# A change to a kernel

A Trainium2 kernel in Tile. Each change is traced through the code before it is run; then its result is given, and at the end why.

## The inputs

From the reference program:

~~~python
kernel_name = 'mk_adaln_d1_jaxref_r4_ba4b26'
_drawn_inputs = setup_inputs
def setup_inputs(seed: int=0):
    np.random.seed(seed)
    _w = jnp.asarray
    def _L0_attn_setup():
        import jax, jax.numpy as jnp
        import numpy as np
        NUM_HEADS = 16
        key = jax.random.key(seed)
        k1, k2, k3, k4 = jax.random.split(key, 4)
        B, N, D = (4, 512, 256)
        inputs = jax.random.normal(k1, (B, N, D), dtype=jnp.float32)
        w_in = jax.random.normal(k2, (3 * D, D), dtype=jnp.float32) * D ** (-0.5)
        w_out = jax.random.normal(k3, (D, D), dtype=jnp.float32) * D ** (-0.5)
        b_out = jax.random.normal(k4, (D,), dtype=jnp.float32) * 0.02
        return {'inputs': inputs, 'w_in': w_in, 'w_out': w_out, 'b_out': b_out}
    _L0_attn_in = _L0_attn_setup()
    def _L0_ffn_setup():
        import jax, jax.numpy as jnp
        import numpy as np
        DIM = 256
        def _reference_tuple_inner(x, W_r, W_k, W_v, mu_r, mu_k):
            B, T, C = x.shape
            x_prev = jnp.concatenate([jnp.zeros((B, 1, C), x.dtype), x[:, :-1, :]], axis=1)
            xr = mu_r * x + (1.0 - mu_r) * x_prev
            xk = mu_k * x + (1.0 - mu_k) * x_prev
            r = jax.nn.sigmoid(jnp.einsum('btc,dc->btd', xr, W_r))
            k = jnp.einsum('btc,dc->btd', xk, W_k)
            k_act = jnp.square(jax.nn.relu(k))
            out = r * jnp.einsum('btc,dc->btd', k_act, W_v)
            new_state = x[:, -1, :]
            return (out, new_state)
        key = jax.random.key(seed)
        ks = jax.random.split(key, 6)
        B, T, C = (8, 512, DIM)
        x = jax.random.normal(ks[0], (B, T, C), dtype=jnp.float32)
        s = 1.0 / np.sqrt(C)
        W_r = jax.random.uniform(ks[1], (C, C), jnp.float32, -s, s)
        W_k = jax.random.uniform(ks[2], (C, C), jnp.float32, -s, s)
        W_v = jax.random.uniform(ks[3], (C, C), jnp.float32, -s, s)
        mu_r = jax.random.uniform(ks[4], (C,), jnp.float32)
        mu_k = jax.random.uniform(ks[5], (C,), jnp.float32)
        return {'x': x, 'W_r': W_r, 'W_k': W_k, 'W_v': W_v, 'mu_r': mu_r, 'mu_k': mu_k}
    _L0_ffn_in = _L0_ffn_setup()
    _L0_c = _w((lambda *s: np.random.randn(*s).astype(np.float32) * 0.05)(8, 256))
    _L0_wmod = _w((lambda *s: np.random.randn(*s).astype(np.float32) * 0.05)(256, 6 * 256) * 256 ** (-0.5))
    _d = {'L0_attn_inputs': _L0_attn_in['inputs'], 'L0_attn_w_in': _L0_attn_in['w_in'], 'L0_attn_w_out': _L0_attn_in['w_out'], 'L0_attn_b_out': _L0_attn_in['b_out'], 'L0_ffn_W_r': _L0_ffn_in['W_r'], 'L0_ffn_W_k': _L0_ffn_in['W_k'], 'L0_ffn_W_v': _L0_ffn_in['W_v'], 'L0_ffn_mu_r': _L0_ffn_in['mu_r'], 'L0_ffn_mu_k': _L0_ffn_in['mu_k'], 'L0_c': _L0_c, 'L0_wmod': _L0_wmod}
    _x0 = _d['L0_attn_inputs']
    _d['L0_attn_inputs'] = jax.random.normal(jax.random.fold_in(jax.random.key(seed), 1), (8, 1024, 256), dtype=_x0.dtype)
    del _x0
    return _d
def setup_inputs(seed=0):
    import zlib
    import numpy as np
    out = dict(_drawn_inputs(seed))
    spreads = {}
    factors = {'L0_attn_b_out': 25.454,
     'L0_ffn_W_r': 8.0,
     'L0_ffn_W_k': 3.02,
     'L0_ffn_W_v': 2.769,
     'L0_ffn_mu_r': 8.0,
     'L0_ffn_mu_k': 5.006}
    for name, (base, spread) in spreads.items():
        noise = np.random.default_rng([zlib.crc32(name.encode()), seed]).standard_normal(out[name].shape)
        drawn = base * np.exp(spread * noise) if base else spread * noise
        out[name] = jnp.asarray(drawn.astype(out[name].dtype))
    for name, factor in factors.items():
        out[name] = (out[name] * factor).astype(out[name].dtype)
    return out
~~~

## The kernel

This version passes the check below. Parts that the changes do not touch are left out, as marked.

~~~python
from contextlib import ExitStack
import concourse.bass as bass
import concourse.tile as tile
from concourse import mybir
from concourse.masks import make_identity
from concourse._compat import with_exitstack
F32 = mybir.dt.float32
AF = mybir.ActivationFunctionType
ALU = mybir.AluOpType
AX = mybir.AxisListType
PSUM = bass.MemoryType.PSUM
P = 128
B, N, D = 8, 1024, 256
H, HD = 16, 16
DC = D // P
CW = 512
NC = N // CW
NT = CW // P
HG = 4
NG = H // HG
ST = 32
SP = 8
EPS = 1e-5
SCALE = HD**-0.5
MASKED = -1e30
VW = H * (HD + 1) + ST - HD - 1
KEPT = 4
DIAGONAL = [(0,), (1,), (2, 3)]
STEPS = (
    [(0, i, True) for i in DIAGONAL]
    + [(1, (i,), False) for i in range(NT)]
    + [(1, i, True) for i in DIAGONAL]
)
FIRST, WHOLE, LAST = range(3), range(3, 7), range(7, 10)
LAG = len(STEPS)
GROUP_ENDS = {2: (0, 1, 2), 4: (3, 4), 6: (5, 6), 9: (7, 8, 9)}
@with_exitstack
def adaln_block(
    ctx: ExitStack,
    tc: tile.TileContext,
    x: bass.AP,
    wqk: bass.AP,
    wv: bass.AP,
    wo: bass.AP,
# ... lines 45 to 53 left out
):
    nc = tc.nc
    const = ctx.enter_context(tc.tile_pool(name="const", bufs=1))
    sb = ctx.enter_context(tc.tile_pool(name="sb", bufs=1))
    dram = ctx.enter_context(tc.tile_pool(name="dram", bufs=1, space=bass.MemoryType.DRAM))
    ps_t = ctx.enter_context(tc.tile_pool(name="ps_t", bufs=4, space=PSUM))
    ps_s = ctx.enter_context(tc.tile_pool(name="ps_s", bufs=2, space=PSUM))
    def bank(name):
        return ps_t.tile([P, CW], F32, tag="t", name=name)
    issued = {}
    strict = [False]
    class InOrder:
        def __init__(self, engine, always=False):
            self.engine, self.always = engine, always
        def __getattr__(self, name):
            f = getattr(self.engine, name)
            def g(*args, **kwargs):
                made = f(*args, **kwargs)
                if self.always or strict[0]:
                    before = issued.get(id(self))
                    if before:
                        tc.add_manual_dep(
                            made.ins,
                            before.name,
                            mybir.DependencyInfo(
                                mybir.DependencyClass.NoSync, mybir.DependencyReason.DATA
                            ),
                            reason="in order",
                        )
                    issued[id(self)] = made.ins
                return made
            return g
    pe, dve, act = InOrder(nc.tensor, True), InOrder(nc.vector), InOrder(nc.scalar)
    pool, sync = InOrder(nc.gpsimd), InOrder(nc.sync)
    clock = [-1]
    due = []
    def later(f, steps=1, urgent=False):
        if strict[0]:
            due.append((clock[0] + steps, not urgent, f))
        else:
            f()
    def transfers():
        some = sorted((d for d in due if d[0] <= clock[0]), key=lambda d: d[1])
        due[:] = [d for d in due if d[0] > clock[0]]
        for _, _, f in some:
            f()
    A = {(b, c): {} for b in range(B) for c in range(NC)}
    G = [dict() for _ in range(B)]
    U = [dict() for _ in range(B * NG)]
    def tokens(ap, b, c):
        return ap[b, c * CW : (c + 1) * CW, :].rearrange("(t p) d -> p t d", p=P)
    def load_xa(b, c):
        place = dict(tag="xb", bufs=3) if (b, c) == (0, 1) else dict(tag="xa")
        A[b, c]["xa"] = sb.tile([P, NT, D], F32, name=f"xa{b}_{c}", **place)
        sync.dma_start(A[b, c]["xa"], tokens(x, b, c))
    load_xa(0, 0)
    def load(ap, cols, name):
        t = const.tile([P, DC, cols], F32, tag=name, name=name)
        sync.dma_start(t, ap.rearrange("(c p) e -> p c e", p=P))
        return t
    scT = load(cT, B, "scT")
    wm = []
    for n, k in enumerate((0, 1, 3, 4)):
        wm.append(sb.tile([P, DC, D], F32, tag="w", bufs=8, name=f"wm{n}"))
        if n < 2:
            sync.dma_start(
                wm[n], wmod[:, k * D : (k + 1) * D].rearrange("(c p) e -> p c e", p=P)
            )
    padded = []
    for c in range(DC):
        padded.append(
            sb.tile([P, 2 * H, ST], F32, tag="mix", bufs=2, name=f"padded{c}")
        )
        sync.dma_start(
            padded[c], wqk[c * P : (c + 1) * P, :].rearrange("p (h e) -> p h e", e=ST)
        )
    load_xa(0, 1)
    for n, k in ((2, 3), (3, 4)):
        sync.dma_start(
            wm[n], wmod[:, k * D : (k + 1) * D].rearrange("(c p) e -> p c e", p=P)
        )
    wqk_sb = const.tile([P, DC, 2 * D], F32, tag="wqk_sb", name="wqk_sb")
    wv_sb = load(wv, D, "wv_sb")
    wgate = const.tile([P, DC, 2, D], F32, tag="wgate", name="wgate")
    for n, k in enumerate((2, 5)):
        sync.dma_start(
            wgate[:, :, n, :],
            wmod[:, k * D : (k + 1) * D].rearrange("(c p) e -> p c e", p=P),
# ... lines 142 to 146 left out
    mus = const.tile([P, 2, DC], F32, tag="mus", name="mus")
    for n, mu in enumerate((mu_r, mu_k)):
        sync.dma_start(mus[:, n, :], mu.rearrange("(c p) -> p c", p=P))
    b_bc = const.tile([P, D], F32, tag="b_bc", name="b_bc")
    sync.dma_start(b_bc, b_out.partition_broadcast(P))
    ident = const.tile([P, P], F32, tag="ident", name="ident")
    make_identity(nc, ident)
    m_half = const.tile([P, NT], F32, tag="m_half", name="m_half")
    pool.memset(m_half, -0.5)
    q_of, k_of = [], []
    for u in range(KEPT):
        q_of.append(const.tile([P, N], F32, tag=f"q{u}", name=f"q{u}"))
        k_of.append(const.tile([P, N], F32, tag=f"k{u}", name=f"k{u}"))
    zero = const.tile([P, 1], F32, tag="zero", name="zero")
    one = const.tile([P, 1], F32, tag="one", name="one")
    pool.memset(zero, 0.0)
    pool.memset(one, 1.0)
    def clear_strips(u, engine=None):
        if engine is None:
            act.copy(q_of[u], zero.to_broadcast([P, N]))
            act.copy(k_of[u], one.to_broadcast([P, N]))
        else:
            engine.memset(q_of[u], 0.0)
            engine.memset(k_of[u], 1.0)
    v_of = []
    for n in range(2 * NC):
        v_of.append(const.tile([P, NT, VW], F32, tag=f"v{n}", name=f"v{n}"))
    padded_of = [
        [
            [
                dram.tile([NC, 2 * HG, ST, CW], F32, tag=f"pad{m}{n}{half}", name=f"pad{m}{n}{half}")
                for half in range(2)
            ]
# ... lines 180 to 183 left out
    def clear_dram(m, half):
        for n, of in enumerate((q_of[3], k_of[3])):
            for c in range(NC):
                sync.dma_start(padded_of[m][n][half][c, :, HD:, :], of[:, :CW])
    def clear_v(n):
        to = v_of[n].rearrange("p t e -> p (t e)")
        act.copy(to, one.to_broadcast([P, NT * VW]))
    def strips(t):
        return t.rearrange("(j s) n -> j s n", s=ST)
    def row_of(t):
        return strips(t)[:, HD, :]
    def v_tile(b, i):
        return v_of[(b * NC + i // NT) % (2 * NC)][:, i % NT]
    modT = const.tile([P, 4, DC, B], F32, tag="modT", name="modT")
    sg = const.tile([P, DC, B], F32, tag="sg", name="sg")
    act.activation(sg, scT, AF.Tanh, scale=0.5)
    dve.tensor_scalar(sg, sg, 1.0, 0.5, ALU.add, ALU.mult)
    dve.tensor_mul(scT, scT, sg)
    def modulation(n0):
        pm = bank(f"pm{n0}")
        for n in (n0, n0 + 1):
            for f in range(DC):
                at = ((n - n0) * DC + f) * B
                for c in range(DC):
                    pe.matmul(
                        pm[:, at : at + B],
                        wm[n][:, c, f * P : (f + 1) * P],
                        scT[:, c, :],
                        start=(c == 0),
                        stop=(c == DC - 1),
                    )
        dve.tensor_copy(
            modT[:, n0 : n0 + 2].rearrange("p k f b -> p (k f b)"), pm[:, : 2 * DC * B]
        )
        dve.tensor_scalar_add(modT[:, n0 + 1], modT[:, n0 + 1], 1.0)
    SHIFT_A, SCALE_A, SHIFT_B, SCALE_B = range(4)
    gates_of = dram.tile([B, 2 * D], F32, tag="gates", name="gates")
    def gates():
        pg = bank("pg")
        for c in range(DC):
            pe.matmul(
                pg[:B, :],
                scT[:, c, :],
                wgate[:, c].rearrange("p n e -> p (n e)"),
                start=(c == 0),
                stop=(c == DC - 1),
            )
        both = sb.tile([B, 2, 2 * D], F32, tag="h", bufs=2, name="gates")
        sign, gate = both[:, 0, :], both[:, 1, :]
        act.activation(gate, pg[:B, :], AF.Abs)
        dve.tensor_scalar(sign, pg[:B, :], 0.0, 2.0, ALU.is_ge, ALU.mult)
        dve.tensor_scalar_max(gate, gate, 0.25)
        dve.scalar_tensor_tensor(gate, sign, -1.0, gate, ALU.add, ALU.mult)
        dve.tensor_scalar_mul(gate[:, D:], gate[:, D:], 0.5)
        later(lambda: sync.dma_start(gates_of, gate))
    def rows_of_gates(b):
        G[b]["gates"] = sb.tile([P, 2 * D], F32, tag="gates", name=f"gates{b}")
        sync.dma_start(G[b]["gates"], gates_of[b, :].partition_broadcast(P))
    def fold(b, n):
        gate = G[b]["gates"]
        name, of = (("wo", wo_sb), ("wv", wfv_sb))[n]
        G[b][name] = sb.tile([P, DC, D], F32, tag=f"{name}b", bufs=2, name=f"{name}b{b}")
        for c in range(DC):
            pool.tensor_mul(G[b][name][:, c, :], of[:, c, :], gate[:, n * D : (n + 1) * D])
        if n == 0:
            G[b]["bias"] = sb.tile([P, D], F32, tag="biasb", bufs=2, name=f"biasb{b}")
            pool.tensor_mul(G[b]["bias"], b_bc, gate[:, :D])
    def statistics(xt, S, tag, half):
        if half == 0:
            S["st"] = sb.tile([P, NT, 6], F32, tag="st", bufs=2, name=f"st{tag}")
            S["mv"] = sb.tile([P, NT, 2], F32, tag="mv", bufs=2, name=f"mv{tag}")
            S["rs"] = sb.tile([P, NT], F32, tag="rs", bufs=2, name=f"rs{tag}")
            S["away"] = sb.tile([P, NT], F32, tag="away", bufs=2, name=f"away{tag}")
        st, mv, rs = S["st"], S["mv"], S["rs"]
        for t in (2 * half, 2 * half + 1):
            dve.bn_stats(st[:, t, :], xt[:, t, :])
            dve.bn_aggr(mv[:, t, :], st[:, t, :])
        of = slice(2 * half, 2 * half + 2)
        dve.tensor_scalar_add(rs[:, of], mv[:, of, 1], EPS)
        pool.tensor_tensor(rs[:, of], rs[:, of], m_half[:, of], ALU.pow)
        away = S["away"][:, of]
        pool.tensor_mul(away, mv[:, of, 0], rs[:, of])
        pool.tensor_scalar_mul(away, away, -1.0)
    def normalise(xt, S, tag, half):
        if half == 0:
            S["h"] = sb.tile([P, NT, D], F32, tag="h", bufs=2, name=f"h{tag}")
        h, mv, rs = S["h"], S["mv"], S["rs"]
        for t in (2 * half, 2 * half + 1):
            if strict[0]:
                act.activation(
                    h[:, t, :],
                    xt[:, t, :],
                    AF.Identity,
                    bias=S["away"][:, t : t + 1],
                    scale=rs[:, t : t + 1],
                )
            else:
                dve.tensor_scalar(
                    h[:, t, :],
# ... lines 283 to 285 left out
                    ALU.subtract,
                    ALU.mult,
                )
    def transposed(h, to, b, d, shift, scale, name):
        pt = bank(name)
        for t in range(NT):
            pe.transpose(
                pt[:, t * P : (t + 1) * P], h[:, t, d * P : (d + 1) * P], ident
            )
        act.activation(
            to,
            pt,
            AF.Identity,
            bias=modT[:, shift, d, b : b + 1],
            scale=modT[:, scale, d, b : b + 1],
        )
    def rows(to, lhs, rhs, ts):
        for n, t in enumerate(ts):
            for d in range(DC):
                pe.matmul(
                    to[:, n * D : (n + 1) * D],
                    lhs[:, d, t * P : (t + 1) * P],
                    rhs[:, d, :],
                    start=(d == 0),
                    stop=(d == DC - 1),
                )
    def prep(b, c):
        S = A[b, c]
        def stats(half):
            statistics(S["xa"], S, f"a{b}_{c}", half)
        def norm(half):
            normalise(S["xa"], S, f"a{b}_{c}", half)
            if half == 0:
                return
            nxt = b * NC + c + 1
            if 1 < nxt < B * NC:
                later(lambda: load_xa(nxt // NC, nxt % NC))
        def turn():
            S["hT"] = sb.tile([P, DC, CW], F32, tag="hT", bufs=2, name=f"hT{b}_{c}")
            for d in range(DC):
                name = f"pta{b}_{c}_{d}"
                transposed(S["h"], S["hT"][:, d, :], b, d, SHIFT_A, SCALE_A, name)
        def qk(n, half):
            pq = bank(f"pq{b}_{c}_{n}_{half}")
            at = n * D + half * P
            for d in range(DC):
                pe.matmul(
                    pq,
                    wqk_sb[:, d, at : at + P],
                    S["hT"][:, d, :],
                    start=(d == 0),
                    stop=(d == DC - 1),
                )
            w = sb.tile([P, CW], F32, tag="qk", bufs=2, name=f"qk{b}_{c}_{n}_{half}")
            if n == 0:
                act.mul(w, pq, SCALE)
            else:
                act.copy(w, pq)
            def to_strips():
                queue = act if n else sync
                for g2 in range(2):
                    to = (q_of, k_of)[n][(b * NG + 2 * half + g2) % KEPT]
                    for j in range(HG):
                        queue.dma_start(
                            to[j * ST : j * ST + HD, c * CW : (c + 1) * CW],
                            w[(g2 * HG + j) * HD : (g2 * HG + j + 1) * HD, :],
                        )
            if b or half:
                later(lambda: sync.dma_start(padded_of[b % 2][n][half][c, :, :HD, :], w))
            else:
                to_strips()
        def v(t0):
            pv = bank(f"pv{b}_{c}_{t0}")
            rows(pv, S["hT"], wv_sb, (t0, t0 + 1))
            to = v_of[(b * NC + c) % (2 * NC)]
            act.copy(
                to[:, t0 : t0 + 2, : H * (HD + 1)].rearrange(
                    "p t (h e) -> p t h e", e=HD + 1
                )[:, :, :, :HD],
                pv.rearrange("p (t h e) -> p t h e", t=2, e=HD),
            )
        return dict(
            stats0=lambda: stats(0),
            stats1=lambda: stats(1),
            norm0=lambda: norm(0),
            norm1=lambda: norm(1),
            turn=turn,
            q0=lambda: qk(0, 0),
            k0=lambda: qk(1, 0),
            q1=lambda: qk(0, 1),
            k1=lambda: qk(1, 1),
            v0=lambda: v(0),
            v2=lambda: v(2),
        )
    def to_chip(u):
        b, g = divmod(u, NG)
        for n, of in enumerate((q_of, k_of)):
            heads = slice(g % 2 * HG, (g % 2 + 1) * HG)
            sync.dma_start(
                of[u % KEPT].rearrange("p (c n) -> p c n", c=NC),
                padded_of[b % 2][n][g // 2][:, heads].rearrange("c h s n -> (h s) c n"),
            )
    def maxima(u, k, half):
        c, tiles, diagonal = STEPS[k]
        V = U[u]
        q, kk = q_of[u % KEPT], k_of[u % KEPT]
        if ("max", c) not in V:
            V["max", c] = sb.tile(
                [P, c + 1, HG * NT], F32, tag=f"max{c}", bufs=2, name=f"max{u}_{c}"
            )
        mx = V["max", c][:, 0 if diagonal else 1]
        js = (2 * half, 2 * half + 1)
        pp = ps_s.tile([P, 2, CW], F32, tag="s", name=f"pp{u}_{k}_{half}")
        parts, at = [], 0
        for i in tiles:
            t = NT - 1 - i if diagonal else i
            n = (t + 1) * P if diagonal else CW
            parts.append((t, slice(at, at + n)))
            at += n
        def products(m):
            if m >= len(parts):
                return
            t, cols = parts[m]
            q0 = c * CW + t * P
            k0 = c * CW if diagonal else 0
            for n2, j in enumerate(js):
                rs = slice(j * ST, (j + 1) * ST)
                pe.matmul(
                    pp[:, n2, cols],
                    q[rs, q0 : q0 + P],
                    kk[rs, k0 : k0 + cols.stop - cols.start],
                    start=True,
                    stop=True,
                )
        def largest():
            for t, cols in parts:
                n = cols.stop - cols.start
                to = mx[:, t * HG + js[0] : t * HG + js[0] + 2]
                if diagonal:
                    for n2 in range(2):
                        dve.tensor_tensor_reduce(
                            out=pp[:, n2, cols],
                            in0=pp[:, n2, cols],
                            in1=mask[:, CW - n :],
                            scale=1.0,
                            scalar=-3e38,
                            op0=ALU.add,
                            op1=ALU.max,
                            accum_out=to[:, n2 : n2 + 1],
                        )
                else:
                    dve.tensor_reduce(to, pp[:, :, cols], AX.X, ALU.max)
        return products, largest
    def join(u, c):
        V = U[u]
        if c:
            mx = V["max", c]
            dve.tensor_max(mx[:, 0], mx[:, 0], mx[:, 1])
    def subtract(u, c):
        V = U[u]
        mx = V["max", c]
        pt = bank(f"pmx{u}_{c}")
        for t in range(NT):
            pe.transpose(
                pt[:HG, t * P : (t + 1) * P], mx[:, 0, t * HG : (t + 1) * HG], ident
            )
        row = sb.tile([HG, CW], F32, tag="mrow", name=f"mrow{u}_{c}")
        act.mul(row, pt[:HG, :], -1.0)
        later(
            lambda: sync.dma_start(row_of(q_of[u % KEPT])[:, c * CW : (c + 1) * CW], row),
            urgent=True,
        )
    def parts_of(k):
        c, tiles, diagonal = STEPS[k]
        parts, at = [], 0
        for i in tiles:
            lo = i * P if diagonal else 0
            parts.append((c * NT + i if diagonal else i, lo, slice(at, at + CW - lo)))
            at += CW - lo
        return parts, at
    def weights(u, k, half):
        c, _, diagonal = STEPS[k]
        V = U[u]
        q, kk = q_of[u % KEPT], k_of[u % KEPT]
        js = (2 * half, 2 * half + 1)
        pw = [ps_t.tile([P, CW], F32, tag="t", name=f"pw{u}_{k}_{j}") for j in js]
        parts, total = parts_of(k)
        def products(m):
            if m >= len(parts):
                return
            kt, lo, cols = parts[m]
            for n2, j in enumerate(js):
                rs = slice(j * ST, (j + 1) * ST)
                pe.matmul(
                    pw[n2][:, cols],
                    kk[rs, kt * P : (kt + 1) * P],
                    q[rs, c * CW + lo : (c + 1) * CW],
                    start=True,
                    stop=True,
                )
        def exponentials():
            w = sb.tile([P, 2, CW], F32, tag="w", bufs=8, name=f"w{u}_{k}_{half}")
            for n2 in range(2):
                act.activation(w[:, n2, :total], pw[n2][:, :total], AF.Exp)
            if diagonal:
                blocks = len(parts)
                on = w.rearrange("p h (m q) -> p h m q", q=CW // 2)[:, :, :blocks, :P]
                pool.affine_select(
                    out=on,
                    in_=on,
                    pattern=[[0, 2], [0, blocks], [1, P]],
                    compare_op=ALU.is_ge,
                    fill=0.0,
                    base=0,
# ... lines 500 to 503 left out
    def attend(u, k):
        c = STEPS[k][0]
        V = U[u]
        b, g = divmod(u, NG)
# ... lines 508 to 510 left out
        for m, (at, kt, lo, cols) in enumerate(parts):
# ... lines 512 to 519 left out
        if ("o", c) not in V:
            V["o", c] = sb.tile([P, CW], F32, tag="o", bufs=3, name=f"o{u}_{c}")
            act.copy(V["o", c], po)
        elif strict[0]:
            more = sb.tile([P, CW], F32, tag="more", bufs=2, name=f"more{u}_{k}")
# ... lines 525 to 528 left out
    def gather(u, c):
        V = U[u]
        b, g = divmod(u, NG)
        S = A[b, c]
        if g == 0:
            S["oT"] = sb.tile([P, DC, CW], F32, tag=f"oT{c}", bufs=2, name=f"oT{b}_{c}")
        if g % 2 == 0:
            S["od"] = dram.tile([2 * HG, ST, CW], F32, tag="od", bufs=4, name=f"od{u}_{c}")
        od = S["od"][(g % 2) * HG : (g % 2 + 1) * HG]
        sync.dma_start(od.rearrange("h s n -> (h s) n"), V["o", c])
        at = (g % 2) * HG * HD
# ... lines 540 to 542 left out
    def gather_last(u, c):
        o = U[u]["o", c]
        b, g = divmod(u, NG)
        pt = bank(f"psum{u}")
        for t in range(NT):
            pe.transpose(pt[:, t * P : (t + 1) * P], o[:, t * P : (t + 1) * P], ident)
        inv = sb.tile([P, NT, HG], F32, tag="few", bufs=2, name=f"inv{u}")
        dve.reciprocal(inv, pt.rearrange("p (t j s) -> p t j s", t=NT, s=ST)[:, :, :, HD])
        wide = sb.tile([P, NT, HG, ST], F32, tag="over", bufs=2, name=f"wide{u}")
# ... lines 552 to 568 left out
    def spread_sums(b, c, d):
        S = A[b, c]
        S["few", d] = sb.tile([2 * HG * SP, CW // SP], F32, tag="few", bufs=2, name=f"few{b}_{c}_{d}")
        sync.dma_start(S["few", d], S["od"][:, HD, :].rearrange("h (s q) -> h s q", s=SP))
    def invert(b, c, d):
        few = A[b, c]["few", d]
        dve.reciprocal(few, few)
    def write_over(b, c, d):
        S = A[b, c]
        over = dram.tile([2 * HG, CW], F32, tag="over", bufs=4, name=f"over{b}_{c}_{d}")
        sync.dma_start(over.rearrange("h (s q) -> (h s) q", s=SP), S["few", d])
        S["overs", d] = over
    def read_over(b, c, d):
        S = A[b, c]
        S["over", d] = sb.tile([P, CW], F32, tag="over", bufs=2, name=f"ov{b}_{c}_{d}")
        sync.dma_start(
            S["over", d],
            S["overs", d].unsqueeze(1).to_broadcast([2 * HG, HD, CW]),
        )
    def divide(b, c, d):
        S = A[b, c]
        pool.tensor_mul(S["oT"][:, d, :], S["oT"][:, d, :], S["over", d])
    def post(b, c):
        S = A[b, c]
        before = {}
        def load_xb():
            S["x"] = sb.tile([P, NT, D], F32, tag="xb", bufs=3, name=f"xb{b}_{c}")
            sync.dma_start(S["x"], tokens(x, b, c))
        def bias():
            for t in range(NT):
                pool.tensor_add(S["x"][:, t, :], S["x"][:, t, :], G[b]["bias"])
        def flat(t0):
            return S["x"][:, t0 : t0 + 2, :].rearrange("p t e -> p (t e)")
        def project(t0):
            py = bank(f"py{b}_{c}_{t0}")
            rows(py, S["oT"], G[b]["wo"], (t0, t0 + 1))
            dve.tensor_add(flat(t0), flat(t0), py)
        def stats(half):
            statistics(S["x"], S, f"b{b}_{c}", half)
        def norm(half):
            normalise(S["x"], S, f"b{b}_{c}", half)
        def turn():
            S["h2T"] = sb.tile([P, DC, CW + 1], F32, tag="h2T", name=f"h2T{b}_{c}")
            if c == 0:
                pool.memset(S["h2T"][:, :, 0:1], 0.0)
            else:
                pool.tensor_copy(S["h2T"][:, :, 0:1], A[b, 0]["edge"])
            for d in range(DC):
                to = S["h2T"][:, d, 1:]
                transposed(S["h"], to, b, d, SHIFT_B, SCALE_B, f"ptb{b}_{c}_{d}")
        def mix():
            if c == 0:
                S["edge"] = sb.tile([P, DC, 1], F32, tag="edge", name=f"edge{b}")
                pool.tensor_copy(S["edge"], S["h2T"][:, :, CW:])
            S["step"] = sb.tile([P, DC, CW], F32, tag="step", name=f"step{b}_{c}")
            S["mix"] = sb.tile([P, DC, CW], F32, tag="mix", bufs=2, name=f"mix{b}_{c}")
            for d in range(DC):
                pool.tensor_sub(
                    S["step"][:, d, :], S["h2T"][:, d, 1:], S["h2T"][:, d, :CW]
                )
        def mixed(n, d):
            dve.scalar_tensor_tensor(
                (S["mix"], S["step"])[n][:, d, :],
                S["step"][:, d, :],
                mus[:, n, d : d + 1],
                S["h2T"][:, d, :CW],
                ALU.mult,
                ALU.add,
            )
        def receptance(t0):
            pr = bank(f"pr{b}_{c}_{t0}")
            rows(pr, S["mix"], wr_sb, (t0, t0 + 1))
            r = sb.tile([P, CW], F32, tag="r", bufs=2, name=f"r{b}_{c}_{t0}")
            act.activation(r, pr, AF.Tanh, scale=0.5)
            S["r", t0] = r
        def key(e):
# ... lines 645 to 653 left out
            if e == 0:
                S["ka"] = sb.tile([P, DC, CW], F32, tag="mix", bufs=2, name=f"ka{b}_{c}")
# ... lines 656 to 658 left out
        def value(t0):
            pv = bank(f"pkv{b}_{c}_{t0}")
            rows(pv, S["ka"], G[b]["wv"], (t0, t0 + 1))
            r = S["r", t0]
            dve.scalar_tensor_tensor(r, r, 1.0, pv, ALU.add, ALU.mult)
            pool.tensor_add(flat(t0), flat(t0), r)
            if t0:
                later(lambda: sync.dma_start(tokens(out, b, c), S["x"]))
        def tail():
            def both(f):
                f(0)
                f(1)
            def columns(half):
                return slice(half * CW // 2, (half + 1) * CW // 2)
            both(lambda half: project(2 * half))
            st = sb.tile([P, NT, 6], F32, tag="st", bufs=2, name="st_last")
            mv = sb.tile([P, NT, 2], F32, tag="mv", bufs=2, name="mv_last")
            rs = sb.tile([P, NT], F32, tag="rs", bufs=2, name="rs_last")
            h = sb.tile([P, NT, D], F32, tag="h", bufs=2, name="h_last")
# ... lines 678 to 695 left out
            h2T = sb.tile([P, DC, CW + 1], F32, tag="h2T", name="h2T_last")
# ... lines 697 to 715 left out
            step = sb.tile([P, DC, CW], F32, tag="step", name="step_last")
            S["mix"] = sb.tile([P, DC, CW], F32, tag="mix", bufs=2, name="mix_last")
# ... lines 718 to 736 left out
            S["ka"] = sb.tile([P, DC, CW], F32, tag="mix", bufs=2, name="ka_last")
            def keys(half):
# ... lines 739 to 749 left out
                ka = S["ka"][:, :, of]
                act.activation(ka, pk, AF.Relu)
                dve.tensor_mul(ka, ka, ka)
            both(lambda half: (receptance(2 * half), keys(half)))
            def values(half):
                t0 = 2 * half
                pv = bank(f"pkv_last{half}")
                rows(pv, S["ka"], G[b]["wv"], (t0, t0 + 1))
                r = S["r", t0]
                dve.scalar_tensor_tensor(r, r, 1.0, pv, ALU.add, ALU.mult)
                dve.tensor_add(flat(t0), flat(t0), r)
                (sync, act)[half].dma_start(
                    tokens(out, b, c)[:, t0 : t0 + 2, :], S["x"][:, t0 : t0 + 2, :]
                )
            both(values)
        return dict(
            load=load_xb,
            bias=bias,
            project0=lambda: project(0),
            project2=lambda: project(2),
            stats0=lambda: stats(0),
            stats1=lambda: stats(1),
            norm0=lambda: norm(0),
            norm1=lambda: norm(1),
            turn=turn,
            mix=mix,
            mixed00=lambda: mixed(0, 0),
# ... lines 777 to 788 left out
    def step(T, T1, S, now, fill):
        alone = not (T and S)
        clock[0] = now
        transfers()
        parts = []
        for half in range(2):
            if T:
                parts.append((half, weights(*T, half)))
            if S:
                parts.append((half, maxima(*S, half if alone else 1 - half)))
        for half in range(1 if alone else 2):
            some = [p for at, p in parts if alone or at == half]
            for m in range(2):
                for products, _ in some:
                    products(m)
            for _, after in some:
                after()
        while soon and soon[0][0] <= now:
            soon.pop(0)[1]()
        for f in fill:
            f()
        if T1 and T1[1] in GROUP_ENDS:
            finish(T1, now)
        if S:
            u, c = S[0], STEPS[S[1]][0]
            left[u, c] = left.get((u, c), sum(c == other for other, _, _ in STEPS)) - 1
            if left[u, c] == 0:
                join(u, c)
                soon.append((now + 1, lambda: subtract(u, c)))
        soon.sort(key=lambda z: z[0])
    def finish(T, now):
        u, k = T
        attend(u, k)
        c = STEPS[k][0]
        if k == ends[u, c][-1]:
            b, g = divmod(u, NG)
            if u >= B * NG - 2 and c:
                soon.append((now + 1, lambda: gather_last(u, c)))
                return
            soon.append((now + 1, lambda: gather(u, c)))
            if g % 2:
                for n, f in enumerate((spread_sums, invert, write_over, read_over)):
                    soon.append((now + 2 + n, lambda f=f: f(b, c, g // 2)))
                soon.append((now + 7, lambda: divide(b, c, g // 2)))
    left = {}
    n_fill = NG * len(STEPS)
    units = [(u, k) for u in range(B * NG) for k in range(len(STEPS))]
    order_s, order_t = list(units), list(units)
    y, z = B * NG - 2, B * NG - 1
    order_s[-2 * LAG :] = [
        *[(y, k) for k in (*FIRST, *WHOLE)],
        *[(z, k) for k in FIRST],
        *[(y, k) for k in LAST],
        *[(z, k) for k in (*LAST, *WHOLE)],
    ]
    order_t[-2 * LAG :] = [
        *[(y, k) for k in FIRST],
        *[(z, k) for k in FIRST],
# ... lines 847 to 850 left out
    for u, k in order_t:
        ends.setdefault((u, STEPS[k][0]), []).append(k)
    slots, early = ([[] for _ in range(len(units) + LAG)] for _ in range(2))
    POST = """
    -12 x.load; -6 x.bias; 4 x.project0; 5 x.stats0; 6 x.project2; 8 y.load; 13 x.norm0; 13 y.bias;
    13 x.stats1; 14 x.norm1; 14 y.project0; 15 x.turn; 15 y.stats0; 16 y.norm0; 16 x.mix;
    16 y.project2; 17 x.mixed00; 18 x.mixed01; 19 x.mixed10; 19 x.mixed11; 21 x.receptance0;
    22 x.receptance2; 23 y.stats1; 24 y.norm1; 24 x.key0; 25 y.turn; 26 x.key1; 26 y.mix;
    27 y.mixed00; 28 x.value0; 28 y.mixed01; 29 y.mixed10; 29 y.mixed11; 31 x.value2;
    32 y.receptance0; 34 y.receptance2; 36 y.key0; 38 y.key1; 41 y.value0; 49 y.value2
    """
    POST_LAST = """
    -12 x.load; -6 x.bias; 4 x.project0; 5 x.stats0; 6 x.project2; 8 y.load; 8 x.stats1; 9 x.norm0;
    10 x.norm1; 10 y.bias; 11 x.turn; 12 x.mix; 13 x.mixed00; 14 y.project0; 13 x.mixed01;
    14 x.mixed10; 15 x.mixed11; 16 y.project2; 16 y.stats0; 18 x.receptance0; 18 y.stats1;
    19 x.receptance2; 19 y.norm0; 20 y.norm1; 21 x.key0; 21 y.turn; 22 x.key1; 22 y.mix;
    23 y.mixed00; 24 x.value0; 23 y.mixed01; 24 y.mixed10; 25 y.mixed11; 26 x.value2;
    28 y.receptance0; 29 y.receptance2; 31 y.key0; 32 y.key1; 34 y.value0; 36 y.value2
    """
    PREP = """
    -7 m.stats0; -7 m.stats1; -6 m.norm0; -5 m.norm1; -4 m.turn; -1 m.q0; -1 m.k0; 2 m.q1;
    3 n.stats0; 3 n.stats1; 4 n.norm0; 5 n.norm1; 6 n.turn; 8 m.k1; 11 m.v0; 12 m.v2; 18 n.q0;
    18 n.k0; 19 n.q1; 19 n.k1; 29 n.v0; 29 n.v2
    """
    GATES = "20 rows; 23 fold0; 33 fold1"
    START = """
    0 n.turn; 0 n.q0; 0 n.k0; 2 m.q1; 2 m.k1; 3 m.v0; 3 m.v2; 4 n.q1; 4 n.k1; 6 n.v0; 6 n.v2
    """
    END = """
    28 x.load; 30 x.bias; 34 x.project0; 34 x.project2; 35 x.stats0; 35 x.stats1; 36 x.norm0; 36 x.norm1;
    37 x.turn; 37 x.mix; 38 x.mixed00; 38 x.mixed01; 38 x.mixed10; 38 x.mixed11; 38 y.load; 39 y.bias; 39 x.receptance0;
    39 x.receptance2
    """
    def place(table, at, **of):
        for item in table.split(";"):
            n, name = item.split()
            whose, _, what = name.rpartition(".")
            f = of[whose][what] if whose else of[what]
            (early if what.startswith("norm") else slots)[at + int(n)].append(f)
    first, second = prep(0, 0), prep(0, 1)
    place(START, 0, m=first, n=second)
    for n, m, half in ((1, 0, 1), (4, 1, 0), (6, 1, 1), (8, 0, 0)):
        slots[n].append(lambda m=m, half=half: clear_dram(m, half))
    slots[5].append(lambda: modulation(2))
    slots[7].append(gates)
    slots[6].append(lambda: clear_v(2))
    slots[7].append(lambda: clear_v(3))
    for u in range(2, B * NG):
        n = max((u - 3) * len(STEPS) + LAG + 1, LAG + u)
        if u >= NG and u % NG == 0:
            n += len(STEPS)
        slots[n].append(lambda u=u: to_chip(u))
    ready = {}
    for b in range(B):
        at = LAG + b * n_fill
        ready[b] = post(b, 0), post(b, 1)
        if b:
            place(POST if b < B - 1 else POST_LAST, at, x=ready[b - 1][0], y=ready[b - 1][1])
        if b < B - 1:
            place(PREP, at, m=prep(b + 1, 0), n=prep(b + 1, 1))
        place(
            GATES,
            at if b < B - 1 else at - LAG,
            rows=lambda b=b: rows_of_gates(b),
            fold0=lambda b=b: fold(b, 0),
            fold1=lambda b=b: fold(b, 1),
        )
    place(END, at, x=ready[b][0], y=ready[b][1])
    mask = const.tile([P, CW], F32, tag="mask", name="mask")
    pool.memset(mask, 0.0)
    pool.affine_select(
        out=mask,
        in_=mask,
        pattern=[[-1, CW]],
        compare_op=ALU.is_ge,
        fill=MASKED,
        base=CW - P,
        channel_multiplier=1,
    )
    clear_strips(0, dve)
    clear_strips(1, pool)
    clear_strips(3)
    for n in range(2):
        clear_v(n)
    first["stats0"](), first["stats1"]()
    first["norm0"](), first["norm1"]()
    modulation(0)
    for c in range(DC):
        act.copy(
            wqk_sb[:, c, :].rearrange("p (h e) -> p h e", e=HD), padded[c][:, :, :HD]
        )
    for f in ("turn", "q0", "k0"):
        first[f]()
    for f in ("stats0", "stats1", "norm0", "norm1"):
        second[f]()
    strict[0] = True
    for now, f in enumerate(e + f for e, f in zip(early, slots)):
        step(
            order_t[now - LAG] if now >= LAG else None,
            order_t[now - LAG - 1] if now > LAG else None,
            order_s[now] if now < len(order_s) else None,
            now,
            f,
        )
    strict[0] = False
    finish(order_t[-1], len(slots))
    strict[0] = True
    while soon or due:
        clock[0] += 1
        transfers()
        while soon and soon[0][0] <= clock[0]:
            soon.pop(0)[1]()
    strict[0] = False
    for f in ("key0", "key1", "value0", "value2"):
        ready[B - 1][0][f]()
# ... lines 966 to 978 left out
):
# ... lines 980 to 982 left out
    w_in = np.asarray(L0_attn_w_in)
    qk = np.zeros((2, H, ST, D), w_in.dtype)
    qk[:, :, :HD] = w_in[: 2 * D].reshape(2, H, HD, D)
    given = {
        "x": L0_attn_inputs,
        "wqk": qk.reshape(2 * H * ST, D).T,
        "wv": w_in[2 * D :].T,
        "wo": np.asarray(L0_attn_w_out).T,
# ... lines 991 to 998 left out
    }
    nc = bacc.Bacc("TRN2", target_bir_lowering=False, num_devices=1)
    arrays, args = {}, []
    for name, a in given.items():
        a = np.ascontiguousarray(a)
        arrays[f"in_{name}"] = a
        args.append(
            nc.dram_tensor(
# ... lines 1007 to 1009 left out
    args.append(nc.dram_tensor("out_0", (B, N, D), F32, kind="ExternalOutput").ap())
# ... lines 1011 to 1015 left out
~~~

## The check

Each version is built for the chip and then run in the instruction-level simulator with its race detector on. The run must end, and the outputs must be finite and agree with the reference within bounds. A version can fail by a data race, a semaphore race, a deadlock, NaN or inf, wrong values, a read of memory that it has not written, or a refusal by the build. The simulator fills memory that was never written with NaN and refuses most reads of bytes that still belong to an earlier tile. Tile gives a tile its slot at its first write; tiles of one tag take their slots in the order in which the code first writes them, while other ready work may be reordered; a deadlock over slots is found when the kernel is built.

## Change 1, to the kernel above

~~~diff
--- before.py
+++ after.py
@@ -62,6 +62,7 @@
         return ps_t.tile([P, CW], F32, tag="t", name=name)
     issued = {}
     strict = [False]
+    start = [False]
     class InOrder:
         def __init__(self, engine, always=False):
             self.engine, self.always = engine, always
@@ -69,7 +70,7 @@
             f = getattr(self.engine, name)
             def g(*args, **kwargs):
                 made = f(*args, **kwargs)
-                if self.always or strict[0]:
+                if self.always or strict[0] or start[0]:
                     before = issued.get(id(self))
                     if before:
                         tc.add_manual_dep(
@@ -124,10 +125,15 @@
         padded.append(
             sb.tile([P, 2 * H, ST], F32, tag="mix", bufs=2, name=f"padded{c}")
         )
-        sync.dma_start(
-            padded[c], wqk[c * P : (c + 1) * P, :].rearrange("p (h e) -> p h e", e=ST)
-        )
+    of_padded = wqk.rearrange("(c p) (h e) -> c p h e", p=P, e=ST)
+    def load_padded(heads):
+        for n in range(2):
+            of = slice(n * H + heads.start, n * H + heads.stop)
+            for c in range(DC):
+                sync.dma_start(padded[c][:, of, :], of_padded[c, :, of, :])
+    load_padded(slice(0, HG))
     load_xa(0, 1)
+    load_padded(slice(HG, H))
     for n, k in ((2, 3), (3, 4)):
         sync.dma_start(
             wm[n], wmod[:, k * D : (k + 1) * D].rearrange("(c p) e -> p c e", p=P)
@@ -161,13 +167,9 @@
     one = const.tile([P, 1], F32, tag="one", name="one")
     pool.memset(zero, 0.0)
     pool.memset(one, 1.0)
-    def clear_strips(u, engine=None):
-        if engine is None:
-            act.copy(q_of[u], zero.to_broadcast([P, N]))
-            act.copy(k_of[u], one.to_broadcast([P, N]))
-        else:
-            engine.memset(q_of[u], 0.0)
-            engine.memset(k_of[u], 1.0)
+    def clear_strips(u):
+        act.copy(q_of[u], zero.to_broadcast([P, N]))
+        act.copy(k_of[u], one.to_broadcast([P, N]))
     v_of = []
     for n in range(2 * NC):
         v_of.append(const.tile([P, NT, VW], F32, tag=f"v{n}", name=f"v{n}"))
@@ -196,9 +198,6 @@
         return v_of[(b * NC + i // NT) % (2 * NC)][:, i % NT]
     modT = const.tile([P, 4, DC, B], F32, tag="modT", name="modT")
     sg = const.tile([P, DC, B], F32, tag="sg", name="sg")
-    act.activation(sg, scT, AF.Tanh, scale=0.5)
-    dve.tensor_scalar(sg, sg, 1.0, 0.5, ALU.add, ALU.mult)
-    dve.tensor_mul(scT, scT, sg)
     def modulation(n0):
         pm = bank(f"pm{n0}")
         for n in (n0, n0 + 1):
@@ -231,10 +230,12 @@
         both = sb.tile([B, 2, 2 * D], F32, tag="h", bufs=2, name="gates")
         sign, gate = both[:, 0, :], both[:, 1, :]
         act.activation(gate, pg[:B, :], AF.Abs)
-        dve.tensor_scalar(sign, pg[:B, :], 0.0, 2.0, ALU.is_ge, ALU.mult)
-        dve.tensor_scalar_max(gate, gate, 0.25)
-        dve.scalar_tensor_tensor(gate, sign, -1.0, gate, ALU.add, ALU.mult)
-        dve.tensor_scalar_mul(gate[:, D:], gate[:, D:], 0.5)
+        act.copy(sign, pg[:B, :])
+        pool.tensor_scalar(sign, sign, 0.0, 2.0, ALU.is_ge, ALU.mult)
+        pool.tensor_scalar_max(gate, gate, 0.25)
+        pool.tensor_scalar_add(sign, sign, -1.0)
+        pool.tensor_mul(gate, gate, sign)
+        pool.tensor_scalar_mul(gate[:, D:], gate[:, D:], 0.5)
         later(lambda: sync.dma_start(gates_of, gate))
     def rows_of_gates(b):
         G[b]["gates"] = sb.tile([P, 2 * D], F32, tag="gates", name=f"gates{b}")
@@ -341,19 +342,7 @@
                 act.mul(w, pq, SCALE)
             else:
                 act.copy(w, pq)
-            def to_strips():
-                queue = act if n else sync
-                for g2 in range(2):
-                    to = (q_of, k_of)[n][(b * NG + 2 * half + g2) % KEPT]
-                    for j in range(HG):
-                        queue.dma_start(
-                            to[j * ST : j * ST + HD, c * CW : (c + 1) * CW],
-                            w[(g2 * HG + j) * HD : (g2 * HG + j + 1) * HD, :],
-                        )
-            if b or half:
-                later(lambda: sync.dma_start(padded_of[b % 2][n][half][c, :, :HD, :], w))
-            else:
-                to_strips()
+            later(lambda: sync.dma_start(padded_of[b % 2][n][half][c, :, :HD, :], w))
         def v(t0):
             pv = bank(f"pv{b}_{c}_{t0}")
             rows(pv, S["hT"], wv_sb, (t0, t0 + 1))
@@ -377,6 +366,21 @@
             v0=lambda: v(0),
             v2=lambda: v(2),
         )
+    def direct(c, n, g):
+        pq = bank(f"pd{c}_{n}_{g}")
+        for d in range(DC):
+            pe.matmul(
+                pq,
+                padded[d][:, n * H + g * HG : n * H + (g + 1) * HG, :].rearrange("p h e -> p (h e)"),
+                A[0, c]["hT"][:, d, :],
+                start=(d == 0),
+                stop=(d == DC - 1),
+            )
+        to = (q_of, k_of)[n][g][:, c * CW : (c + 1) * CW]
+        if n == 0:
+            act.mul(to, pq, SCALE)
+        else:
+            act.activation(to, pq, AF.Identity, bias=below)
     def to_chip(u):
         b, g = divmod(u, NG)
         for n, of in enumerate((q_of, k_of)):
@@ -874,7 +878,12 @@
     """
     GATES = "20 rows; 23 fold0; 33 fold1"
     START = """
-    0 n.turn; 0 n.q0; 0 n.k0; 2 m.q1; 2 m.k1; 3 m.v0; 3 m.v2; 4 n.q1; 4 n.k1; 6 n.v0; 6 n.v2
+    0 n.turn; 7 m.v0; 8 m.v2; 10 m.q1; 11 m.k1; 12 n.v0; 13 n.v2; 14 n.q1; 15 n.k1
+    """
+    PREP_FIRST = """
+    0 m.stats0; 1 m.stats1; 2 m.norm0; 3 m.norm1; 4 m.turn; 5 n.stats0; 6 n.stats1; 6 m.q0;
+    7 n.norm0; 8 m.k0; 8 n.norm1; 9 n.turn; 11 n.q0; 12 n.k0; 14 m.v0; 16 m.v2; 18 m.q1; 19 m.k1;
+    21 n.q1; 22 n.k1; 28 n.v0; 29 n.v2
     """
     END = """
     28 x.load; 30 x.bias; 34 x.project0; 34 x.project2; 35 x.stats0; 35 x.stats1; 36 x.norm0; 36 x.norm1;
@@ -889,14 +898,17 @@
             (early if what.startswith("norm") else slots)[at + int(n)].append(f)
     first, second = prep(0, 0), prep(0, 1)
     place(START, 0, m=first, n=second)
+    for n, of in enumerate(((1, 0, 0), (1, 1, 0), (0, 0, 1), (0, 1, 1), (1, 0, 1), (1, 1, 1))):
+        slots[1 + n].append(lambda of=of: direct(*of))
+    slots[9].append(lambda: compact())
     for n, m, half in ((1, 0, 1), (4, 1, 0), (6, 1, 1), (8, 0, 0)):
         slots[n].append(lambda m=m, half=half: clear_dram(m, half))
-    slots[5].append(lambda: modulation(2))
-    slots[7].append(gates)
+    slots[16].append(gates)
+    slots[9].append(lambda: modulation(2))
     slots[6].append(lambda: clear_v(2))
     slots[7].append(lambda: clear_v(3))
     for u in range(2, B * NG):
-        n = max((u - 3) * len(STEPS) + LAG + 1, LAG + u)
+        n = max((u - 3) * len(STEPS) + LAG + 1, LAG + u + 5)
         if u >= NG and u % NG == 0:
             n += len(STEPS)
         slots[n].append(lambda u=u: to_chip(u))
@@ -907,7 +919,7 @@
         if b:
             place(POST if b < B - 1 else POST_LAST, at, x=ready[b - 1][0], y=ready[b - 1][1])
         if b < B - 1:
-            place(PREP, at, m=prep(b + 1, 0), n=prep(b + 1, 1))
+            place(PREP if b else PREP_FIRST, at, m=prep(b + 1, 0), n=prep(b + 1, 1))
         place(
             GATES,
             at if b < B - 1 else at - LAG,
@@ -927,22 +939,35 @@
         base=CW - P,
         channel_multiplier=1,
     )
-    clear_strips(0, dve)
-    clear_strips(1, pool)
+    below = const.tile([P, 1], F32, tag="below", name="below")
+    def warm(count, name):
+        pt = bank(name)
+        for n in range(count):
+            pe.matmul(pt[:, :P], ident, ident, start=True, stop=True)
+    def compact():
+        for c in range(DC):
+            act.copy(
+                wqk_sb[:, c, :].rearrange("p (h e) -> p h e", e=HD), padded[c][:, :, :HD]
+            )
+    start[0] = True
+    dve.tensor_reduce(
+        below, ident.rearrange("p (j m s) -> p j m s", m=2, s=HD)[:, :, 1, :], AX.XY, ALU.add
+    )
     clear_strips(3)
+    warm(18, "warm0")
+    act.activation(sg, scT, AF.Tanh, scale=0.5)
+    dve.tensor_scalar(sg, sg, 1.0, 0.5, ALU.add, ALU.mult)
+    dve.tensor_mul(scT, scT, sg)
     for n in range(2):
         clear_v(n)
     first["stats0"](), first["stats1"]()
     first["norm0"](), first["norm1"]()
     modulation(0)
-    for c in range(DC):
-        act.copy(
-            wqk_sb[:, c, :].rearrange("p (h e) -> p h e", e=HD), padded[c][:, :, :HD]
-        )
-    for f in ("turn", "q0", "k0"):
-        first[f]()
+    first["turn"]()
+    direct(0, 0, 0), direct(0, 1, 0)
     for f in ("stats0", "stats1", "norm0", "norm1"):
         second[f]()
+    start[0] = False
     strict[0] = True
     for now, f in enumerate(e + f for e, f in zip(early, slots)):
         step(
~~~

### Trace

1. Inventory, in diff order.
   - A `start` flag widens `InOrder`.
   - `padded` (tag `mix`) is filled by eight DMAs instead of two, around `load_xa(0, 1)`.
   - `clear_strips` keeps only its ACT form.
   - The three `sg`/`scT` instructions move down.
   - `gates` moves its arithmetic to ACT and pool.
   - `qk` loses `to_strips`.
   - `direct` is new: one PSUM `t` bank, writes `q_of`/`k_of` 0 and 1.
   - `START` changes and `PREP_FIRST` is new.
   - The slots of `direct`, `compact`, `gates`, `modulation(2)` and `to_chip` change.
   - `below`, `warm` and `compact` are new, and the start-up is reordered.

2. Does `padded` get all its bytes? `load_padded(slice(0, HG))` covers heads 0..3 and 16..19. `load_padded(slice(HG, H))` covers 4..15 and 20..31. All 32 heads are covered for both c. First writes come in the order padded[0], padded[1]. The next `mix` tile is written in `post`, long after slot 9.

3. `direct` shapes: `padded[d][:, n*H+g*HG : n*H+(g+1)*HG, :]` is [128, 4, 32], contiguous, so 128 stationary columns. `hT[:, d, :]` is [128, 512] and the output is one full bank. Output partition j*32+e is head g*4+j, channel e, which matches `rs = slice(j*ST, (j+1)*ST)`. The host array `qk` holds zeros at e >= 16.

4. Who now sets rows 16..31 of strips 0 and 1, since their clears are gone? For q, zero weights give 0, times SCALE, so 0. For k, `bias=below` adds 1 where needed: `below` sums `ident` over columns with m=1, giving 1 exactly on partitions with p mod 32 >= 16. The view [P, 4, 16] under `AX.XY` yields [P, 1], an fp32 per-partition bias that ScalarE takes. The old contents (q 0, k 1) are reproduced.

5. Does a `direct` write wipe the row of negated maxima? `subtract(0, 0)` runs at slot 3 and its DMA goes at step 4, into columns 0..511 of q_of[0]. `direct(1, 0, 0)` at slot 1 writes columns 512..1023. `subtract(0, 1)` comes at 10. `direct` on strip 1 ends at slot 6, and u=1 starts at 10. No `direct` write comes after the row DMA into the same columns.

6. Are reads served in time? Maxima of u=0: k=0 at step 0 reads columns written by `direct(0, 0, 0)` and `direct(0, 1, 0)` at start-up. k=3 at step 3 reads q for c=1, from slot 1. k=7 at step 7 reads k for c=1, from slot 2. `A[0, 1]["hT"]` is made by `n.turn` in slot 0.

7. `wqk_sb`: `compact` writes it at slot 9. First readers are `m.q1` at 10, `m.k1` at 11, then 14 and 15. Neither `q0` nor `k0` of batch 0 is placed any more, so none reads it earlier. `wm[2]` and `wm[3]` are read by `modulation(2)` at slot 9. Tag `w` has eight slots and four hold wm tiles, so steps 10 and 11 take the rest and step 12 reuses released ones. The B modulation is read only in `post`, far later.

8. Strip 2: batch 0 half 1 stores go out at steps 11, 12, 15, 16. `to_chip(2)` is at max(1, 10+2+5) = 17 and `to_chip(3)` at 18. Pads come from `clear_dram(0, 1)` at slot 1, whose source strip 3 is cleared by ACT before it. u=2 maxima start at 20. For u=4 the slot is 21+10 = 31; batch 1 `q0`/`k0` run at 16, 18, 21, 22, stored one step later. u=6 at 41 follows `n.k1` at 32.

9. Values: batch 0 `v0`/`v2` are at 7, 8 and 12, 13. The earliest `attend` is T1 k=2 at step 13, needing v_of[0]. T1 k=9 at 20 needs v_of[1]. `attend` is partly left out, but its `parts` name those key tiles. Batch 1 writes v_of[2] and v_of[3] at 24, 26, 38, 39, after `clear_v` at 6 and 7.

10. Could slots of `hT` or `h` form a cycle? `hT` has two bufs: hT1_0 at 14 needs hT0_0, last read by `m.k1` at 11. hT1_1 at 19 needs hT0_1, last read at 15. `h`: ha0_0, ha0_1, then ha1_0 at 12, `gates` at 16 in the slot of ha0_1 (read by slot 0's turn), and ha1_1 at 17 after the turn at 14. `gates` leaves by DMA at 17, before ha2_0 at 44. No tile waits on a later release.

11. `xa`: `second["norm1"]` loads xa1_0 at once. `norm1` of batch 1 c=0 at 13 queues xa1_1 for 14, and its statistics run at 15 and 16. `norm` entries are in `early`, yet stats precede them by at least a slot: 10/12, 11/13, 15/17, 16/18. `qk` tiles at 10, 11, 14, 15, 16, 18 are each stored one step later, within two bufs.

12. `gates`: ACT reads `pg` twice, and pool touches only the SBUF tile, so GpSimd stays out of PSUM. sign becomes 0 or 2, then -1 or 1, times max(|g|, 0.25): the old formula. The DMA at 17 precedes `rows` at 30. `scT` is finished at start-up before `modulation(0)`.

13. `warm`: 18 matmuls with `start=True` into one bank that nobody reads. TensorE completes matmuls in program order, and the tile is released after its last accessor. `ident` is written before.

14. Can the `start` ordering deadlock? Edges follow program order on each engine, and data edges and tag order do too, so no cycle arises. `start[0] = False` comes before the strict part, with nothing issued between.

15. Space: `below` adds 32 padded bytes. Visible tags, taking the omitted weight tiles as 2048 bytes each, come to about 210,272 of about 212,800 bytes, leaving about 2.5 KB. An unseen tile blurs that sum, but the old version fitted and 32 bytes is small.

16. Weighing: no fault was met. The riskiest new access is `direct` writing all 128 partitions of strips 0 and 1 without prior clearing. It is closed by `act.activation(to, pq, AF.Identity, bias=below)` with the zero padding of `wqk`. Next is `wqk_sb` filled late, closed by `slots[9].append(lambda: compact())` ahead of slot 10. The forecast is that the version should pass.

Verdict before the run: it passes the check (chance of passing: 88 in 100).

### Result

The version passed the check. It also gave the right result on a Trainium2 chip.

## Why change 1 passed

A near version deadlocked:

~~~text
DeadlockException: Deadlock detected!
Tile w0_3_0_602 (needed by I-603, InstActivation from kernel.py::72) is waiting for a slot of tag 'w' of pool 'sb' (bufs=8); all of that tag's slots are held by w0_0_0_462, w0_0_1_472, w0_1_0_514, w0_1_1_524, w0_2_0_558, w0_2_1_574, wm2_77, wm3_78.
Tile pmx1_0_614 (needed by I-615, InstMatmult from kernel.py::72) is waiting for a slot of tag 't' of pool 'ps_t' (bufs=4); all of that tag's slots are held by pw0_3_0_591, pw0_3_1_592, pw0_3_2_595, pw0_3_3_596.
If the tiles on a line above must be live at the same time, raise bufs= for their tag or give some of them another tag.
  line 1036, in kernel: with tile.TileContext(nc) as tc:
~~~

From that version to this one:

~~~diff
--- before.py
+++ after.py
@@ -905,5 +905,5 @@
         slots[n].append(lambda m=m, half=half: clear_dram(m, half))
     slots[16].append(gates)
-    slots[20].append(lambda: modulation(2))
+    slots[9].append(lambda: modulation(2))
     slots[6].append(lambda: clear_v(2))
     slots[7].append(lambda: clear_v(3))
~~~

The fragile place is tag `w` with `bufs=8`, shared by the four modulation weight tiles and by the exponential tiles `w{u}_{k}_{half}`. `modulation(0)` at start-up is the last reader of `wm[0]` and `wm[1]`; `modulation(2)` is the last reader of `wm[2]` and `wm[3]`.

From step 10 each step writes two `w` tiles. The first `attend` comes from `finish` for k=2 at step 13, and `step` runs that step's exponentials before it calls `finish`. Steps 10 to 13 therefore need 2 × 4 = 8 slots before anything is handed back. `modulation(0)` has already freed `wm[0]` and `wm[1]`, and `slots[9].append(lambda: modulation(2))` frees `wm[2]` and `wm[3]` before step 10, so exactly eight slots are there.

The near version had `slots[20].append(lambda: modulation(2))`. Its message lists `wm2_77`, `wm3_78` and the six tiles of k=0, 1 and 2, while `w0_3_0_602` waits. The release lies in matmuls that `pe`, kept in program order by `InOrder(nc.tensor, True)`, reaches only later. The four `pw0_3` banks cannot be drained by their blocked exponentials, so `pmx1_0_614`, from `subtract(1, 0)` at step 13, waits as well.

The rule comes from the code and the message: the last reader of the old tiles must stand before the claim that would make a ninth live tile, which in the near version is that of `w0_3_0` at step 13. The original slot 5 met it too.

The trace in hindsight. The forecast was right. The risk that the near version exposes lay in step 7, which placed `modulation(2)` correctly but miscounted the slots. False there: "four hold wm tiles, so steps 10 and 11 take the rest". After slot 9 no `wm` tile is live, so steps 10 to 13 take all eight slots, and no exponential tile is released before step 13's `attend`.

Step 14's conclusion holds for this version, but its argument for "so no cycle arises" is unsound: the near version orders its engines by the same rule and still deadlocks over slots, because a later instruction frees what an earlier one needs. Step 10 tested `hT` and `h`, not `w`.

The pass settles the doubt about space in step 15, and the chip result supports `direct` writing uncleared strips.

To carry over. When a tile's last reader is moved to another step in a kernel with in-order engines, count the tiles of its tag claimed before the first release, and check that the reader stands ahead of the claim that would exceed `bufs`.
